# A change to a kernel

A Trainium2 kernel in raw Bass. Each change is traced through the code before it is run; then its result is given, and at the end why.

## The inputs

From the reference program:

~~~python
kernel_name = 'mk_prb_d1_jaxref_r4_03d047'
~~~

The reference program's inputs, by name, type and shape:

~~~text
L0_attn_x: float32 [4, 1024, 256]
L0_attn_in_proj_w: float32 [1024, 256]
L0_attn_conv_w: float32 [512, 1, 4]
L0_attn_conv_b: float32 [512]
L0_attn_x_proj_w: float32 [544, 512]
L0_attn_dt_proj_w: float32 [512, 512]
L0_attn_dt_proj_b: float32 [512]
L0_attn_A_log: float32 [512, 16]
L0_attn_D: float32 [512]
L0_attn_out_proj_w: float32 [256, 512]
L0_ffn_Wr: float32 [256, 32]
L0_ffn_br: float32 [32]
L0_ffn_Wg_s: float32 [256, 128]
L0_ffn_bg_s: float32 [128]
L0_ffn_Wu_s: float32 [256, 128]
L0_ffn_bu_s: float32 [128]
L0_ffn_Wd_s: float32 [128, 256]
L0_ffn_bd_s: float32 [256]
L0_ffn_Wg: float32 [32, 256, 128]
L0_ffn_bg: float32 [32, 128]
L0_ffn_Wu: float32 [32, 256, 128]
L0_ffn_bu: float32 [32, 128]
L0_ffn_Wd: float32 [32, 128, 256]
L0_ffn_bd: float32 [32, 256]
~~~

## The kernel

This version passes the check below. Parts that the changes do not touch are left out, as marked.

~~~python
from contextlib import ExitStack
import concourse.bass as bass
from concourse import mybir
F32 = mybir.dt.float32
F32R = mybir.dt.float32r
I32 = mybir.dt.int32
U32 = mybir.dt.uint32
ALU = mybir.AluOpType
ACT = mybir.ActivationFunctionType
AX = mybir.AxisListType
P = 128
BATCH, SEQ, DM = 4, 1024, 256
TOKENS = BATCH * SEQ
T = 512
TT = T // P
CHUNKS = TOKENS // T
HALVES = SEQ // T
KM = DM // P
DI = 512
G = DI // P
NS = 16
TAPS = 4
PAD = TAPS - 1
NE = 32
TOPK = 8
NI = 128
LN_EPS, SUM_EPS = 1e-5, 1e-9
BELOW_ALL = -3.3e38
W0, ONE_COL, ID_COL = DM, DM + NE, DM + NE + 1
ROW = DM + NE + 2
# ... lines 31 to 34 left out
SURE = TOKENS * TOPK // P
TURNED = 2
ALL_STEPS = CHUNKS * NS
TURNED_STEPS = TURNED * NS
SPREAD_PER_STEP = 8
FIRST_MOE = 38
GU_COLS = 4 * NI
# ... lines 42 to 53 stand in the diff
def wait(eng, semaphore, value):
    if value > 0:
        eng.wait_ge(semaphore, value)
def build_program(nc, io):
    with ExitStack() as ctx:
        def sb(name, shape, dt=F32):
            return ctx.enter_context(nc.sbuf_tensor(name, shape, dt))
# ... lines 61 to 65 left out
        dt_fused = sb("dt_fused", [P, G, DI])
# ... lines 67 to 82 left out
        ident = sb("ident", [P, P])
# ... lines 84 to 88 left out
        token_ids = sb("token_ids", [P, CHUNKS * TT + 1], I32)
        slot_of = sb("slot_of", [P, CHUNKS * TT * TOPK], U32)
# ... lines 91 to 97 stand in the diff
        chosen = chosen_b[:, 0:CHUNKS * TT * NE].rearrange("p (i e) -> p i e", e=NE)
        b_all = [chosen_b[:, i * T:(i + 1) * T] for i in range(3)]
        stats = sb("stats", [P, 2, TT, 6])
        mean_var = sb("mean_var", [P, 2, TT, 2])
        var_eps = sb("var_eps", [P, 2, TT])
        rstd = sb("rstd", [P, 2, TT])
# ... lines 104 to 131 left out
        raw_rows = rows + [u_flat[:, i * TT * ROW:(i + 1) * TT * ROW].rearrange("p (t r) -> p t r", r=ROW)
# ... lines 133 to 136 left out
        o_tok = [scratch[:, i, :].rearrange("p (t d) -> p t d", d=DM) for i in range(2)]
        area = sb("area", [P, 6912])
        w_tile = [area[:, i * W_COLS:(i + 1) * W_COLS] for i in range(W_RING)]
        at = W_RING * W_COLS
        xgT = [area[:, at + i * 512:at + (i + 1) * 512].rearrange("p (k t) -> p k t", k=KM) for i in range(2)]
        at += 1024
        gate_tanh = [area[:, at + i * 256:at + (i + 1) * 256] for i in range(2)]
        at += 512
        gated = area[:, at:at + 256]
        at += 256
        hid = [area[:, at + i * 256:at + (i + 1) * 256] for i in range(2)]
# ... lines 148 to 155 stand in the diff
        place = area[:, 3072:4096].rearrange("p (i e) -> p i e", e=NE)
        const = area[:, 4096:4096 + 578]
        before_row, trash, lane = const[:, 0:P], const[:, P:P + NE], const[:, 160:161]
        expert_no, tile_no = const[0:2 * NE, 161:162], const[0:2 * NE, 162:162 + TILES]
        all_ones = area[:, 4736:4864]
        count_f = area[:, 4864:4896]
# ... lines 162 to 176 left out
        x_w, dt_wT = y[0], y[1]
        p_h = [bank("p_h0"), bank("p_h1")]
        p_u = [bank("p_u0"), bank("p_u1")]
        p_side = bank("p_side")
        p_x = bank("p_x")
        p_gu = bank("p_gu")
# ... lines 183 to 191 stand in the diff
            counted tot scan_mask upto before r_count r_int r_tiles r_tf r_cum r_before r_first r_next r_end r_valid
            place0 place1 place masked slots slot_of spare spare_d spare_m bounds bound_t bound_cols past_upto
            expert_of eid tile_expert
            filled got xnT past_in past_out x_taken conv0 conv conv_tanh xs_sig xs2 z_tanh z_gate sh_tanh sh_sig
            sp_abs  sp_e sp_back sp_rest sp_added sp_ln delta du du_t yz o_tok
# ... lines 197 to 208 stand in the diff
            (shared_w[:, :], io["shared_w"]), (down_b[:, :], io["down_b"]),
            (conv_w[:, :, :], io["conv_w"]), (conv_b[:, :], io["conv_b"]), (dt_b[:, :], io["dt_b"]),
            (a_neg[:, :], io["a_log"]), (half_d[:, :], io["skip_d"]),
            (shared_gb[:, :], io["shared_gb"]), (shared_ub[:, :], io["shared_ub"]),
        ]
        const_loads = [
# ... lines 215 to 240 left out
        turn = {}
        for c_at in range(-1, CHUNKS + 1):
# ... lines 243 to 249 left out
        def alone(table, c, first, behind):
            for s, place_no in sorted(table):
# ... lines 252 to 280 stand in the diff
            return sum(m // NS % 2 == 0 for m in range(n))
# ... lines 282 to 300 stand in the diff
                sp.wait_ge(S["ids"], j + 1)
                sp.dma_start(row_store[j * T:(j + 1) * T, :].rearrange("(t p) r -> p t r", p=P), raw_rows[j % 4])\
                  .then_inc(S["row_kept"], 16)
            def load_x_row(tgt):
                sp.wait_ge(S["row_kept"], 16 * (tgt + 1))
                if tgt > 0:
                    sp.wait_ge(S["filled"], turn["wT", tgt - 1] + 1)
                sp.dma_start(x_row[:, :, :], row_store[tgt * T:(tgt + 1) * T, :].rearrange("(t p) r -> p t r", p=P))\
                  .then_inc(S["x_row"], 16)
            def load_back(j):
                sp.wait_ge(S["row_kept"], 16 * CHUNKS)
                if j >= 2:
                    sp.wait_ge(S_spread[j % 2], 16 * TT * TOPK * (j // 2))
                sp.dma_start(rows[j % 2], row_store[j * T:(j + 1) * T, :].rearrange("(t p) r -> p t r", p=P))\
                  .then_inc(S_row_back[j % 2], 16)
            def keep_b(tgt):
                sp.wait_ge(S["got"], turn["bc", tgt] + 1)
                sp.dma_start(b_store[tgt], x_pad[0][0:NS, 0:T]).then_inc(S["b_kept"], 16)
            def load_b(n):
                k = n % 3
                sp.wait_ge(S["b_kept"], 16 * (n // NS - TURNED + 1))
                if n - 3 >= TURNED_STEPS:
                    sp.wait_ge(S["uP"], 2 * (n - 3 - TURNED_STEPS + 1))
                else:
                    sp.wait_ge(S["masked"], 1)
                sp.dma_start(b_all[k], b_store[n // NS, n % NS:n % NS + 1, :].broadcast_to([P, T]))\
                  .then_inc(S_b[k], 16)
            def load_pair(q):
                if q == 0:
                    sp.wait_ge(S["spread_spare"], 16 * NE)
                    for k in range(2):
                        sp.wait_ge(S_spread[k], 16 * TT * TOPK * (CHUNKS // 2))
# ... lines 333 to 342 stand in the diff
                    w = tile % W_RING
                    if tile >= W_RING:
# ... lines 345 to 370 stand in the diff
                    load_x_row(c + 1)
                if n % 4 == 1 and 2 <= (n - 1) // 4 < CHUNKS:
# ... lines 373 to 375 left out
                if TURNED_STEPS <= n + 2 < ALL_STEPS:
                    load_b(n + 2)
                if pairs_in(n + 1)[:1] == [0]:
                    load_pair(0)
                    load_pair(1)
# ... lines 381 to 387 stand in the diff
            pool.memset(ones_row[:, :], 1.0).then_inc(S["c_pool"], 1)
            pool.memset(no_past[:, :, :], 0.0).then_inc(S["c_pool"], 1)
            pool.memset(spare_row[:, 0:ID_COL], 0.0).then_inc(S["c_pool"], 1)
            pool.wait_ge(S["consts"], 16 * len(const_loads))
            pool.tensor_copy(spare_row[:, ID_COL:ROW].bitcast(I32), token_ids[:, CHUNKS * TT:]).then_inc(S["c_pool"], 1)
            for k in range(4):
                pool.memset(raw_rows[k][:, :, ONE_COL:ID_COL], 1.0).then_inc(S["c_pool"], 1)
            def make_rstd(j):
                k = j % 2
                pool.wait_ge(S["mean_var"], TT * (j + 1))
                wait(pool, S["rstd"], j - 1)
                pool.tensor_scalar(var_eps[:, k, :], mean_var[:, k, :, 1], LN_EPS, None, ALU.add)\
                    .then_inc(S["var_eps"], 1)
                pool.wait_ge(S["var_eps"], j + 1)
                wait(pool, S["xn"], TT * (j - 1))
                pool.tensor_tensor(rstd[:, k, :], var_eps[:, k, :], minus_half[:, :], ALU.pow).then_inc(S["rstd"], 1)
            def number_rows(j):
                if j >= 4:
                    pool.wait_ge(S["row_kept"], 16 * (j - 3))
                pool.tensor_copy(raw_rows[j % 4][:, :, ID_COL].bitcast(I32), token_ids[:, j * TT:(j + 1) * TT])\
                    .then_inc(S["ids"], 1)
            def gate_x(g):
                def work(tgt):
                    pool.wait_ge(S["xs_sig"], G * tgt + g + 1)
                    pool.tensor_tensor(xs2[:, g, :], xs2[:, g, :], conv[:, g, :], ALU.mult).then_inc(S["xs2"], 1)
                return work
            def softplus_rest(g):
                def work(tgt):
# ... lines 416 to 420 left out
                    pool.wait_ge(S["got"], turn[f"dt{g}", tgt] + 1)
                    pool.tensor_tensor(delta[tgt % 2][:, g, :], delta[tgt % 2][:, g, :], sp_back[g % 2][:, :], ALU.add)\
                        .then_inc(S["sp_added"], 1)
                return work
# ... lines 425 to 434 stand in the diff
                (8, 1): [("pre", gate_x(0))], (8, 2): [("pre", gate_x(1))],
                (9, 1): [("pre", gate_x(2))], (9, 2): [("pre", gate_x(3))],
# ... lines 437 to 439 left out
            def spread(at):
                tile, k = divmod(at, TOPK)
                j, t = divmod(tile, TT)
                if at == 0:
                    pool.wait_ge(S["slot_of"], 1)
                    pool.wait_ge(S["spare_tiles"], 16)
# ... lines 446 to 450 left out
            def spread_spare(e):
                if e == 0:
                    pool.wait_ge(S["spare"], 1)
                pool.indirect_dma_start(
                    slot_store[:, :], bass.IndirectOffsetOnAxis(ap=spare_slot[:, e:e + 1], axis=0),
                    spare_row[:, :], None).then_inc(S["spread_spare"], 16)
            def spread_some(n):
                for at in range(SPREAD_PER_STEP * n, SPREAD_PER_STEP * (n + 1)):
                    if at < NE:
                        spread_spare(at)
                    elif at < NE + CHUNKS * TT * TOPK:
# ... lines 462 to 473 stand in the diff
                if n == TURNED_STEPS:
                    pool.wait_ge(S["u"], G * TURNED_STEPS)
                if half == 0:
                    pool.wait_ge(S_b[k], 16 * b_loads(n))
                pool.wait_ge(S["du"], 2 * c + half + 1)
# ... lines 479 to 497 left out
            for n in range(ALL_STEPS):
# ... lines 499 to 509 left out
                if n + 1 < ALL_STEPS and not turned((n + 1) // NS):
                    make_u(n + 1, 1)
                q = down_pair(n, 0)
                if q is not None:
# ... lines 514 to 519 stand in the diff
        def _(act):
            def copy_xT(j):
                k = j % 2
                act.wait_ge(S["turned"], j + 1)
                wait(act, S["routed"], j - 1)
                for i in range(KM):
                    act.activation(xT32[k][:, i, :], (p_h, p_u)[k][i][:, :], ACT.Copy).then_inc(S["xT"], 1)
            def router_exp(j):
                act.wait_ge(S["logits"], j + 1)
                wait(act, S["aff"], j)
                act.activation(aff_e[:, :, :], logits[:, :, :], ACT.Exp, scale=-1.0).then_inc(S["aff_e"], 1)
# ... lines 531 to 572 left out
            def take_x(g):
                def work(tgt):
# ... lines 575 to 579 left out
                    if g == 0 and tgt >= 1:
                        act.wait_ge(S["filled"], turn["bcT", tgt - 1] + 1)
                        if tgt > TURNED:
                            act.wait_ge(S["b_kept"], 16 * (tgt - TURNED))
                    source = no_past if tgt % HALVES == 0 else past
                    wait(act, S["past_out"], n - g)
                    act.activation(tile[:, 0:PAD], source[:, g, :], ACT.Copy).then_inc(S["past_in"], 1)
                    act.wait_ge(S["filled"], turn[f"x{g}", tgt] + 1)
                    act.activation(tile[:, PAD:PAD + T], p_side[:, :], ACT.Copy).then_inc(S["got"], 1)
                    act.wait_ge(S["got"], turn[f"x{g}", tgt] + 1)
                    act.wait_ge(S["past_in"], n + 1)
                    if tgt >= 1:
                        act.wait_ge(S["du"], 2 * tgt)
# ... lines 593 to 599 stand in the diff
                return work
            def tanh_conv(g):
                def work(tgt):
                    n = G * tgt + g
                    act.wait_ge(S["conv"], (TAPS - 1) * (n + 1))
                    if tgt >= 1:
                        act.wait_ge(S["filled"], turn["Dx3", tgt - 1] + 1)
                        act.wait_ge(S["du"], 2 * tgt)
                    act.activation(xs2[:, g, :], conv[:, g, :], ACT.Tanh, scale=0.5).then_inc(S["conv_tanh"], 1)
# ... lines 609 to 667 left out
            }
            def make_uT(n, t):
                c, s = divmod(n, NS)
                m = TT * n + t
                if m == 0:
                    act.wait_ge(S["row_kept"], 16 * CHUNKS)
                if t == 0:
                    act.wait_ge(S["got"], turn["duT3", c] + 1)
                if m >= U_SLOTS:
                    act.wait_ge(S["u"], G * ((m - U_SLOTS) // TT + 1))
                act.activation(u_area[:, m % U_SLOTS, :], du[:, t, :], ACT.Copy, scale=bcT[c % 2][:, t, s:s + 1])\
                   .then_inc(S["uT"], 1)
            def make_decay(n, g):
# ... lines 681 to 684 left out
                wait(act, S["scan"], m - 1)
                target = decay_sb[:, g % 2, :] if turned(c) else p_u[g % 2][:, :]
                act.activation(target, delta[c % 2][:, g, :], ACT.Exp, scale=a_neg[:, s * G + g:s * G + g + 1])\
                   .then_inc(S["decay"], 1)
            def gate(q):
                act.wait_ge(S["gu"], q + 1)
                wait(act, S["gated"], q - 1)
                act.activation(gate_tanh[q % 2], p_gu[:, 0:2 * NI], ACT.Tanh, scale=0.5).then_inc(S["gate_tanh"], 1)
            def take_xg(q):
                act.wait_ge(S["x_turned"], q + 1)
                wait(act, S["gu"], q - 1)
# ... lines 696 to 706 stand in the diff
                if r == 2:
                    a_exp()
                if 0 <= r - 2 < CHUNKS:
                    router_exp(r - 2)
                if r in MEANWHILE:
                    alone(table, -1, *MEANWHILE[r])
# ... lines 713 to 765 left out
        def _(dve):
            def constants():
# ... lines 768 to 777 left out
                dve.tensor_scalar(down_b[0:NE, :], down_b[0:NE, :], 2.0, None, ALU.mult).then_inc(S["c_dve"], 1)
                dve.tensor_scalar(a_neg[:, :], a_neg[:, :], -1.0, None, ALU.mult).then_inc(S["c_dve"], 1)
                dve.wait_ge(S["c_dve"], 2)
                dve.wait_ge(S["ident"], 16)
                for g in range(G):
                    dve.tensor_scalar(diag_d[:, g, :], ident[:, :], half_d[:, g:g + 1], None, ALU.mult)\
                       .then_inc(S["c_dve"], 1)
                dve.wait_ge(S["consts"], 16 * len(const_loads))
                dve.tensor_copy(expert_b[:, :], expert_b_raw).then_inc(S["c_dve"], 1)
                dve.wait_ge(S["c_dve"], 13)
                low = slice(NE, 2 * NE)
# ... lines 789 to 806 stand in the diff
                    dve.bn_aggr(mean_var[:, k, t, :], stats[:, k, t, :]).then_inc(S["mean_var"], 1)
            def norm(j):
                k = j % 2
                dve.wait_ge(S["rstd"], j + 1)
# ... lines 811 to 817 stand in the diff
                dve.wait_ge(S["routed"], j + 1)
                wait(dve, S["aff_e"], j)
                wait(dve, S["chosen"], j)
                dve.tensor_copy(logits[:, :, :], bank_at[:, 0:TT * NE].rearrange("p (t e) -> p t e", e=NE))\
                   .then_inc(S["logits"], 1)
            def choose(j):
                dve.wait_ge(S["logits"], j + 1)
                wait(dve, S["without_top"], TT * j)
# ... lines 826 to 835 left out
            def weigh(j):
# ... lines 837 to 847 left out
                dve.tensor_reduce(aff_sum[:, :], aff_top[:, :, :], AX.X, ALU.add).then_inc(S["aff_sum"], 1)
                dve.wait_ge(S["aff_sum"], j + 1)
                dve.tensor_scalar(aff_sum[:, :], aff_sum[:, :], SUM_EPS, None, ALU.add).then_inc(S["aff_sum_eps"], 1)
# ... lines 851 to 853 left out
                dve.scalar_tensor_tensor(
                    out=raw_rows[j % 4][:, :, W0:W0 + NE], in0=aff_top[:, :, :], scalar=0.5,
                    in1=aff_inv[:, :].rearrange("p (t o) -> p t o", o=1).broadcast_to([P, TT, NE]),
                    op0=ALU.mult, op1=ALU.mult).then_inc(S["weight"], 1)
# ... lines 858 to 865 stand in the diff
                dve.wait_ge(S["tot"], 2)
                dve.wait_ge(S["scan_mask"], 3)
                dve.tensor_tensor_scan(upto.rearrange("p e i -> p (e i)"), fresh.rearrange("p e i -> p (e i)"),
                                       totals.rearrange("p e i -> p (e i)"), 0.0, ALU.mult, ALU.add)\
# ... lines 870 to 873 left out
                dve.tensor_tensor(totals, upto, totals, ALU.subtract).then_inc(S["before"], 1)
# ... lines 875 to 983 left out
            def delta_x(half):
                def work(tgt):
# ... lines 986 to 992 left out
                    target = du_turned if turned(tgt) else du
# ... lines 994 to 1041 left out
            def gated_up(q):
                dve.wait_ge(S["gate_tanh"], q + 1)
                wait(dve, S["hid"], q)
                dve.scalar_tensor_tensor(out=gated, in0=gate_tanh[q % 2], scalar=1.0, in1=p_gu[:, 0:2 * NI],
                                         op0=ALU.add, op1=ALU.mult).then_inc(S["gated"], 1)
                dve.wait_ge(S["gated"], q + 1)
                wait(dve, S["down"], q - 1)
                dve.tensor_tensor(hid[q % 2], gated, p_gu[:, 2 * NI:4 * NI], ALU.mult).then_inc(S["hid"], 1)
            for r in range(ROUNDS):
# ... lines 1051 to 1053 left out
                    norm(r - 1)
                if r == 2:
# ... lines 1056 to 1063 stand in the diff
                    choose(r - 2)
                if r in MEANWHILE:
                    alone(table, -1, *MEANWHILE[r])
            route()
            alone(table, -1, *AFTER_ROUTING)
            for n in range(ALL_STEPS):
# ... lines 1070 to 1094 left out
        def _(pe):
            pe.wait_ge(S["ident"], 16)
            def turn_x(j):
                k = j % 2
                wait(pe, S["xT"], KM * (j - 1))
                for t in range(TT):
                    pe.wait_ge(S["xn"], TT * j + t + 1)
                    for i in range(KM):
                        mm = pe.transpose((p_h, p_u)[k][i][:, t * P:(t + 1) * P], raw_rows[j % 4][:, t, i * P:(i + 1) * P],
                                          ident[:, :])
                mm.then_inc(S["turned"], 1)
            def router(j):
                k = j % 2
                if j == 0:
                    pe.wait_ge(S["consts"], 16 * len(const_loads))
                    pe.wait_ge(S["c_pool"], 2)
                pe.wait_ge(S["xT"], KM * (j + 1))
                wait(pe, S["logits"], j - 1)
                for t in range(TT):
# ... lines 1114 to 1116 left out
                    mm = pe.matmul(out, ones_row[:, :], router_b[:, :], start=False, stop=True)
                mm.then_inc(S["routed"], 1)
# ... lines 1119 to 1127 stand in the diff
                pe.wait_ge(S["chosen"], CHUNKS)
                pe.wait_ge(S["scan_mask"], 1)
                pe.wait_ge(S["xT"], KM * CHUNKS)
                flat = chosen.rearrange("p i e -> p (i e)")
                for banks, left in ((p_u, all_ones), (p_h, before_row)):
                    for i in range(2):
                        pe.matmul(banks[i][:, :], left, flat[:, i * T:(i + 1) * T], start=True, stop=True)                          .then_inc(S["counted"], 1)
            def find_experts():
                pe.wait_ge(S["bounds"], 6)
                pe.wait_ge(S["logits"], CHUNKS)
                for i in range(2):
                    mm = pe.transpose(p_gu[0:2 * NE, i * P:(i + 1) * P], bounds[:, i, :], ident[:, :])
                mm.then_inc(S["bound_t"], 1)
# ... lines 1141 to 1146 stand in the diff
                    begin(f"Dx{t}", tgt)
                    for g in range(G):
                        mm = pe.matmul(p_side[:, g * P:(g + 1) * P], xs2[:, g, t * P:(t + 1) * P], diag_d[:, g, :],
                                       start=True, stop=True)
                    mm.then_inc(S["filled"], 1)
                return work
            def turn_y(g):
                def work(tgt):
                    begin(f"yT{g}", tgt)
                    pe.wait_ge(S["y"], TT * NS * (tgt + 1))
                    for t in range(TT):
                        mm = pe.transpose(p_side[:, t * P:(t + 1) * P], y[tgt % 2][:, t, g * P:(g + 1) * P], ident[:, :])
                    mm.then_inc(S["filled"], 1)
                return work
            def out_proj(half, j):
                def work(tgt):
# ... lines 1163 to 1169 left out
                    for g in range(G):
                        mm = pe.matmul(out, z_gate[:, g, mine], out_w[:, g, :], start=False, stop=(g == G - 1))
# ... lines 1172 to 1174 left out
            def in_proj(name, m):
                def work(tgt):
                    begin(f"{name}", tgt)
                    for k in range(KM):
                        mm = pe.matmul(p_side[:, :], in_w[:, k, m * P:(m + 1) * P], xnT[:, k, :],
# ... lines 1180 to 1182 left out
            def shared(name, i):
                def work(tgt):
                    begin(name, tgt)
                    for k in range(KM):
                        at = (2 * i + k) * NI
                        mm = pe.matmul(p_side[:, :], shared_w[:, at:at + NI], xnT[:, k, :],
# ... lines 1189 to 1191 left out
            def turn_xn(k):
                def work(tgt):
                    begin(f"xnT{k}", tgt)
                    pe.wait_ge(S["x_row"], 16 * (tgt + 1))
                    for t in range(TT):
                        mm = pe.transpose(p_side[:, t * P:(t + 1) * P], x_row[:, t, k * P:(k + 1) * P], ident[:, :])
                    mm.then_inc(S["filled"], 1)
                return work
            def turn_w(tgt):
                begin("wT", tgt)
                for t in range(TT):
                    mm = pe.transpose(p_side[0:NE + 1, t * P:(t + 1) * P], x_row[:, t, W0:W0 + NE + 1], ident[:, :])
                mm.then_inc(S["filled"], 1)
            def b_and_c(part):
                def work(tgt):
# ... lines 1207 to 1210 left out
                    for g in range(2 * part, 2 * part + 2):
                        mm = pe.matmul(p_side[0:2 * NS, :], bc_w[:, g, :], xs2[:, g, :],
# ... lines 1213 to 1216 left out
            def turn_bc(tgt):
                begin("bcT", tgt)
                for t in range(TT):
                    mm = pe.transpose(p_side[:, t * 2 * NS:(t + 1) * 2 * NS], bc_sb[:, t * P:(t + 1) * P],
                                      ident[0:2 * NS, 0:2 * NS])
                mm.then_inc(S["filled"], 1)
            def dt_proj(m, part):
                def work(tgt):
# ... lines 1225 to 1228 left out
                    for g in range(2 * part, 2 * part + 2):
                        mm = pe.matmul(p_side[:, :], dt_fused[:, g, m * P:(m + 1) * P], xs2[:, g, :],
# ... lines 1231 to 1234 left out
            def turn_du(t):
                def work(tgt):
                    begin(f"duT{t}", tgt)
                    pe.wait_ge(S["du"], 2 * (tgt + 1))
                    for g in range(G):
                        mm = pe.transpose(p_side[:, g * P:(g + 1) * P], du_turned[:, g, t * P:(t + 1) * P], ident[:, :])
# ... lines 1241 to 1262 left out
            def turn_h(n, t):
                pe.wait_ge(S["scan"], G * (n + 1))
                wait(pe, S["y"], TT * n + t - 1)
                for g in range(G):
                    mm = pe.transpose(p_h[t % 2][:, g * P:(g + 1) * P], h[n % 2][:, g, t * P:(t + 1) * P], ident[:, :])
                mm.then_inc(S["hT"], 1)
            def turn_u(n, g):
                m = G * n + g
                pe.wait_ge(S["uT"], TT * (n + 1))
                wait(pe, S["scan"], m - 1)
                for t in range(TT):
                    slot = (TT * n + t) % U_SLOTS
                    mm = pe.transpose(p_u[g % 2][:, t * P:(t + 1) * P], u_area[:, slot, g * P:(g + 1) * P], ident[:, :])
# ... lines 1276 to 1282 stand in the diff
                        mm = pe.transpose(p_x[:, i * 2 * P + j * P:i * 2 * P + (j + 1) * P],
                                          xt[k][:, j, i * P:(i + 1) * P], ident[:, :])
                mm.then_inc(S["x_turned"], 1)
            def gate_up(q, j):
                if j == 0:
                    pe.wait_ge(S["xgT"], q + 1)
                    wait(pe, S["hid"], q)
# ... lines 1290 to 1296 left out
                for i in range(2):
                    for k in range(KM):
                        at = (2 * i + k) * NI
                        mm = pe.matmul(p_gu[:, i * 2 * NI + j * P:i * 2 * NI + (j + 1) * P], w[:, at:at + NI],
                                       xgT[q % 2][:, k, j * P:(j + 1) * P], start=False,
                                       stop=(j == 1 and i == 1 and k == 1), skip_group_check=True)
                if j == 1:
                    mm.then_inc(S["gu"], 1)
            def down(q):
                pe.wait_ge(S["hid"], q + 1)
                wait(pe, S["y_rows"], 2 * q)
                for j in range(2):
                    mm = pe.matmul(p_dn[:, j * DM:(j + 1) * DM], hid[q % 2][:, j * P:(j + 1) * P],
                                   w_tile[(2 * q + j) % W_RING][:, GU_COLS:W_COLS], start=True, stop=True)
                mm.then_inc(S["down"], 1)
            for r in range(ROUNDS):
# ... lines 1313 to 1320 stand in the diff
            find_experts()
            alone(table, -1, *AFTER_ROUTING)
            turn_u(0, 0)
            turn_u(0, 1)
            for n in range(ALL_STEPS):
# ... lines 1326 to 1413 left out
    feed, io = {}, {}
# ... lines 1415 to 1417 left out
        io[name] = nc.dram_tensor(f"in_{name}", v.shape, mybir.dt.from_np(v.dtype), kind="ExternalInput").ap()
# ... lines 1419 to 1422 left out
~~~

## The check

Each version is built for the chip and then run in the instruction-level simulator with its race detector on. The run must end, and the outputs must be finite and agree with the reference within bounds. A version can fail by a data race, a semaphore race, a deadlock, NaN or inf, wrong values, a read of memory that it has not written, or a refusal by the build. The simulator fills memory that was never written with NaN and refuses most reads of bytes that still belong to an earlier tile. The race detector takes semaphore waits and drains, with what follows from them, as order. Queue order serves between TensorE's matmuls and transposes, except in the row-tile case below; on another engine it does not order a compute instruction's write after an earlier compute instruction's read, whatever the distance. It also counts as data races, when nothing orders them, two engines on one PSUM bank and 32-partition quadrant, reads included; two matmuls from different row tiles of one tiling mode into one bank and quadrant; and two Pool instructions in which different Q7 cores both read or both write the same 16 partitions, the cores being counted from each operand's start partition. A wait on an engine's compute instruction covers its earlier compute instructions. Most reads of SBUF or PSUM bytes last written under another tensor's name are refused, padding included.

## Change 1, to the kernel above

~~~diff
--- before.py
+++ after.py
@@ -42,12 +42,14 @@
 W_COLS = GU_COLS + DM
 W_RING = 6
 X_RING = 4
+COL_RING = 8
+LAST_MOE = 122
 U_SLOTS = 6
 U_HALVES = 3
 def turned(c):
     return c < TURNED
 def pairs_in(n):
-    span = ALL_STEPS - 1 - FIRST_MOE
+    span = LAST_MOE - FIRST_MOE
     at = min(max(n - FIRST_MOE, 0), span)
     upto = min(max(n + 1 - FIRST_MOE, 0), span)
     return list(range(at * PAIRS // span, upto * PAIRS // span))
@@ -91,7 +93,8 @@
         spare_slot = sb("spare_slot", [P, NE], U32)
         row_ring = sb("row_ring", [P, 2, TT, ROW])
         rows = [row_ring[:, i, :, :] for i in range(2)]
-        xt = [row_ring[:, i // 2, 2 * (i % 2):2 * (i % 2) + 2, :] for i in range(X_RING)]
+        ring_flat = row_ring[:, :, :, :].rearrange("p a t r -> p (a t r)")
+        xt = [ring_flat[:, i * 2 * DM:(i + 1) * 2 * DM].rearrange("p (t d) -> p t d", d=DM) for i in range(X_RING)]
         x_row = sb("x_row", [P, TT, ROW])
         spare_row = sb("spare_row", [P, ROW])
         chosen_b = sb("chosen_b", [P, 3 * T])
@@ -148,8 +151,9 @@
         at += 512
         assert at == 6912
         y_rows = [sb(f"y_rows{i}", [P, 2, DM]) for i in range(2)]
-        w_col = sb("w_col", [P, X_RING, 2])
-        x_ln = [area[:, i * 1024:(i + 1) * 1024].rearrange("p (t d) -> p t d", d=DM) for i in range(2)]
+        w_col = sb("w_col", [P, COL_RING, 2])
+        token_of = sb("token_of", [P, COL_RING, 2])
+        x_ln = [area[:, i * 1024:(i + 1) * 1024].rearrange("p (t d) -> p t d", d=DM) for i in range(4)]
         totals = area[:, 0:1024].rearrange("p (e i) -> p e i", e=NE)
         upto = area[:, 1024:2048].rearrange("p (e i) -> p e i", e=NE)
         fresh = area[:, 2048:3072].rearrange("p (e i) -> p e i", e=NE)
@@ -183,9 +187,11 @@
         p_dn = bank("p_dn")
         row_store = nc.dram_tensor("row_store", [TOKENS, ROW], F32).ap()
         slot_store = nc.dram_tensor("slot_store", [XROWS, ROW], F32).ap()
+        odd_sum = nc.dram_tensor("odd_sum", [TOKENS + P, DM], F32).ap()
         b_store = nc.dram_tensor("b_store", [CHUNKS, NS, T], F32).ap()
         names = """setup ident factors consts out_ready spare_tiles row_kept row_back0 row_back1 x_row b_kept
-            x_ln0 x_ln1 b0 b1 b2 xt0 xt1 xt2 xt3 w0 w1 w2 w3 w4 w5 spread0 spread1 spread_spare added
+            x_ln0 x_ln1 x_ln2 x_ln3 b0 b1 b2 xt0 xt1 xt2 xt3 w0 w1 w2 w3 w4 w5 col0 col1 col2 col3 col4 col5 col6 col7 no0 no1 no2 no3 no4 no5 no6 no7
+            spread0 spread1 spread_spare added0 added1 zeroed
             c_pool c_dve c_act fused fused_kept
             stats mean_var var_eps rstd xn turned xT routed logits aff_e top without_top chosen aff_d aff aff_top
             aff_sum aff_sum_eps aff_inv weight ids
@@ -197,12 +203,15 @@
             uT u uP decay scan hT y h_kept
             x_turned xgT gu gate_tanh gated hid down y_rows""".split()
         S = {n: sem("s_" + n) for n in names}
-        S_x_ln = [S["x_ln0"], S["x_ln1"]]
+        S_x_ln = [S[f"x_ln{i}"] for i in range(4)]
         S_spread = [S["spread0"], S["spread1"]]
         S_row_back = [S["row_back0"], S["row_back1"]]
         S_b = [S["b0"], S["b1"], S["b2"]]
         S_xt = [S[f"xt{i}"] for i in range(X_RING)]
         S_w = [S[f"w{i}"] for i in range(W_RING)]
+        S_col = [S[f"col{i}"] for i in range(COL_RING)]
+        S_no = [S[f"no{i}"] for i in range(COL_RING)]
+        S_added = [S["added0"], S["added1"]]
         block = ctx.enter_context(nc.Block())
         setup_loads = [
             (in_w[:, :, :], io["in_wT"]), (bc_w[:, :, :], io["bc_wT"]), (out_w[:, :, :], io["out_wT"]),
@@ -252,29 +261,32 @@
                 if first <= s < behind:
                     beside(table, c, s, place_no)
         ROUNDS = CHUNKS + 3
-        MEANWHILE = {5: (6, 7), 6: (7, 8), 7: (8, 10), 8: (10, 11), 9: (11, 12), 10: (12, 13)}
-        AFTER_ROUTING = (13, 16)
+        MEANWHILE = {4: (6, 7), 5: (7, 8), 6: (8, 10), 7: (10, 11), 8: (11, 12), 9: (12, 13), 10: (13, 15)}
+        AFTER_ROUTING = (15, 16)
         def gu_pair(n, at):
             here = pairs_in(n)
             return here[at] if 0 <= n < ALL_STEPS and at < len(here) else None
         def down_pair(n, at):
-            if n == ALL_STEPS - 1 and at == 0:
+            if n == LAST_MOE and at == 0:
                 return PAIRS - 1
             q = gu_pair(n, at)
             return q - 1 if q else None
-        adds_before, adds_before_out, adds = {}, {}, 0
+        adds_before, adds_before_out, adds = {}, {}, [0, 0]
         for n_at in range(ALL_STEPS):
             c_at, s_at = divmod(n_at, NS)
             for half, q in enumerate((down_pair(n_at - 1, 1), down_pair(n_at, 0))):
                 if q is not None:
-                    adds_before[2 * q], adds_before[2 * q + 1] = adds, adds + 1
-                    adds += 2
+                    for j in range(2):
+                        adds_before[2 * q + j] = adds[j]
+                        adds[j] += 1
                 if s_at == 3 + half and c_at >= 1:
-                    adds_before_out[c_at - 1, half] = adds
-                    adds += 1
+                    adds_before_out[c_at - 1, half] = adds[0]
+                    adds[0] += 1
+        adds_before_odd = adds[0]
+        adds[0] += 1
         for half in range(2):
-            adds_before_out[CHUNKS - 1, half] = adds
-            adds += 1
+            adds_before_out[CHUNKS - 1, half] = adds[0]
+            adds[0] += 1
         def b_loads(n):
             return sum(m % 3 == n % 3 for m in range(TURNED_STEPS, n + 1))
         def h_kept_before(n):
@@ -282,19 +294,21 @@
         @block.sync
         def _(sp):
             def load_x(j):
-                if j >= 2:
-                    sp.wait_ge(S["xn"], TT * (j - 1))
-                sp.dma_start(x_ln[j % 2], io["x"][j * T:(j + 1) * T, :].rearrange("(t p) d -> p t d", p=P))\
-                  .then_inc(S_x_ln[j % 2], 16)
+                if j >= 4:
+                    sp.wait_ge(S["xn"], TT * (j - 3))
+                sp.dma_start(x_ln[j % 4], io["x"][j * T:(j + 1) * T, :].rearrange("(t p) d -> p t d", p=P))\
+                  .then_inc(S_x_ln[j % 4], 16)
             load_x(0)
+            sp.dma_start(ident[:, :], io["ident"]).then_inc(S["ident"], 16)
             load_x(1)
-            sp.dma_start(ident[:, :], io["ident"]).then_inc(S["ident"], 16)
             for dst, src in const_loads:
                 sp.dma_start(dst, src).then_inc(S["consts"], 16)
+            load_x(2)
+            sp.dma_start(x_w[:, :, :], io["x_w"]).then_inc(S["factors"], 16)
+            sp.dma_start(dt_wT[:, :, :], io["dt_wT"]).then_inc(S["factors"], 16)
+            load_x(3)
             for dst, src in setup_loads:
                 sp.dma_start(dst, src).then_inc(S["setup"], 16)
-            sp.dma_start(x_w[:, :, :], io["x_w"]).then_inc(S["factors"], 16)
-            sp.dma_start(dt_wT[:, :, :], io["dt_wT"]).then_inc(S["factors"], 16)
             def keep_rows(j):
                 sp.wait_ge(S["c_pool"], 9)
                 sp.wait_ge(S["weight"], j + 1)
@@ -333,10 +347,10 @@
                     sp.wait_ge(S["spare_tiles"], 16)
                     sp.wait_ge(S["tile_expert"], 1)
                 if q >= X_RING:
-                    sp.wait_ge(S["added"], 16 * (adds_before[2 * (q - X_RING) + 1] + 1))
-                k = q % X_RING
-                source = slot_store[2 * q * P:(2 * q + 2) * P, :].rearrange("(t p) r -> p t r", p=P)
-                sp.dma_start(xt[k], source).then_inc(S_xt[k], 16)
+                    sp.wait_ge(S["x_turned"], q - X_RING + 1)
+                slots = slot_store[2 * q * P:(2 * q + 2) * P, :].rearrange("(t p) r -> p t r", p=P)
+                sp.dma_start(xt[q % X_RING], slots[:, :, 0:DM]).then_inc(S_xt[q % X_RING], 16)
+                k = q % COL_RING
                 for j in range(2):
                     tile = 2 * q + j
                     expert = sp.value_load(tile_expert[0:1, tile:tile + 1], min_val=0, max_val=NE - 1)
@@ -345,26 +359,34 @@
                         sp.wait_ge(S["down"], (tile - W_RING) // 2 + 1)
                     sp.dma_start(w_tile[w], io["expert_w"][bass.ds(expert, 1), :, :].rearrange("o p c -> p (o c)"))\
                       .then_inc(S_w[w], 16)
+                    if j == 0 and q >= COL_RING:
+                        sp.wait_ge(S["y_rows"], 2 * (q - COL_RING) + 2)
                     sp.dma_start(w_col[:, k, j:j + 1], slot_store[tile * P:(tile + 1) * P, bass.ds(expert + W0, 1)],
-                                 allow_slow_non_contiguous=True)\
-                      .then_inc(S_xt[k], 16)
+                                 allow_slow_non_contiguous=True).then_inc(S_col[k], 16)
+                if q >= COL_RING:
+                    for j in range(2):
+                        sp.wait_ge(S_added[j], 16 * (adds_before[2 * (q - COL_RING) + j] + 1))
+                sp.dma_start(token_of[:, k, :], slots[:, :, ID_COL], allow_slow_non_contiguous=True)\
+                  .then_inc(S_no[k], 16)
             for r in range(ROUNDS):
-                if r == 0:
-                    sp.dma_start(io["out"][0:TOKENS, :], io["x"][:, :]).then_inc(S["out_ready"], 16)
-                    sp.dma_start(io["out"][TOKENS:TOKENS + P, :], io["x"][0:P, :]).then_inc(S["out_ready"], 16)
+                if r >= 3:
+                    keep_rows(r - 3)
+                if 4 <= r + 3 < CHUNKS:
+                    load_x(r + 3)
+                if r == 3:
+                    load_x_row(0)
+                if r == 6:
                     sp.wait_ge(S["c_pool"], 5)
-                    sp.wait_ge(S["consts"], 16 * len(const_loads))
                     tail = slot_store[SURE * P:SLOTS, :].rearrange("(k p) r -> p k r", p=P)
                     sp.dma_start(tail, spare_row[:, :].rearrange("p (o r) -> p o r", o=1)
                                  .broadcast_to([P, TILES - SURE, ROW])).then_inc(S["spare_tiles"], 16)
-                if r >= 3:
-                    keep_rows(r - 3)
-                if 2 <= r + 1 < CHUNKS:
-                    load_x(r + 1)
-                if r == 3:
-                    load_x_row(0)
             load_back(0)
             load_back(1)
+            sp.dma_start(io["out"][0:TOKENS, :], io["x"][:, :]).then_inc(S["out_ready"], 16)
+            sp.dma_start(io["out"][TOKENS:TOKENS + P, :], io["x"][0:P, :]).then_inc(S["out_ready"], 16)
+            sp.dma_start(odd_sum[:, :].rearrange("(k p) d -> p k d", p=P),
+                         spare_row[:, 0:DM].rearrange("p (o d) -> p o d", o=1)
+                         .broadcast_to([P, CHUNKS * TT + 1, DM])).then_inc(S["zeroed"], 16)
             for n in range(ALL_STEPS):
                 c, s = divmod(n, NS)
                 if s == 1 and c + 1 < CHUNKS:
@@ -381,7 +403,7 @@
                 for q in pairs_in(n):
                     if q + 2 < PAIRS:
                         load_pair(q + 2)
-            sp.wait_ge(S["added"], 16 * adds)
+            sp.wait_ge(S["added0"], 16 * adds[0])
         @block.gpsimd
         def _(pool):
             pool.memset(minus_half[:, :], -0.5).then_inc(S["c_pool"], 1)
@@ -425,10 +447,10 @@
             def add_out(half):
                 def work(tgt):
                     pool.wait_ge(S["got"], turn[f"out{half}", tgt] + 1)
-                    wait(pool, S["added"], 16 * adds_before_out[tgt, half])
+                    wait(pool, S["added0"], 16 * adds_before_out[tgt, half])
                     first = tgt * T + 2 * half * P
                     target = io["out"][first:first + 2 * P, :].rearrange("(t p) d -> p t d", p=P)
-                    pool.dma_start(target, o_tok[half], accum_op=ALU.add).then_inc(S["added"], 16)
+                    pool.dma_start(target, o_tok[half], accum_op=ALU.add).then_inc(S["added0"], 16)
                 return work
             table = {
                 (3, 1): [("post", add_out(0))], (4, 2): [("post", add_out(1))],
@@ -462,12 +484,23 @@
                         spread(at - NE)
             def add_tile(tile):
                 q, j = divmod(tile, 2)
+                k = q % COL_RING
                 pool.wait_ge(S["y_rows"], tile + 1)
-                pool.wait_ge(S["out_ready"], 32)
-                wait(pool, S["added"], 16 * adds_before[tile])
+                if q == 0:
+                    pool.wait_ge(S["out_ready"], 32)
+                    pool.wait_ge(S["zeroed"], 16)
+                wait(pool, S_added[j], 16 * adds_before[tile])
+                if j == 0:
+                    pool.wait_ge(S_no[k], 16 * (q // COL_RING + 1))
                 pool.indirect_dma_start(
-                    io["out"], bass.IndirectOffsetOnAxis(ap=xt[q % X_RING][:, j, ID_COL:ROW].bitcast(U32), axis=0),
-                    y_rows[q % 2][:, j, :], None, compute_op=ALU.add).then_inc(S["added"], 16)
+                    (io["out"], odd_sum)[j][:, :],
+                    bass.IndirectOffsetOnAxis(ap=token_of[:, k, j:j + 1].bitcast(U32), axis=0),
+                    y_rows[q % 2][:, j, :], None, compute_op=ALU.add).then_inc(S_added[j], 16)
+            def add_odd_sum():
+                pool.wait_ge(S["added0"], 16 * adds_before_odd)
+                pool.wait_ge(S["added1"], 16 * adds[1])
+                flat = [t[0:TOKENS, :].rearrange("(a b) d -> a (b d)", b=8) for t in (io["out"], odd_sum)]
+                pool.dma_start(flat[0], flat[1], accum_op=ALU.add).then_inc(S["added0"], 16)
             def make_u(n, half):
                 c, k = n // NS, n % 3
                 m = 2 * n + half
@@ -514,6 +547,7 @@
                     add_tile(2 * q)
                     add_tile(2 * q + 1)
                 beside(table, c, s, 2)
+            add_odd_sum()
             add_out(0)(CHUNKS - 1)
             add_out(1)(CHUNKS - 1)
         @block.scalar
@@ -593,7 +627,7 @@
                         if turned(tgt - 1):
                             act.wait_ge(S["filled"], turn["duT3", tgt - 1] + 1)
                     if tgt >= 2 and g < 2:
-                        act.wait_ge(S["added"], 16 * (adds_before_out[tgt - 2, g] + 1))
+                        act.wait_ge(S["added0"], 16 * (adds_before_out[tgt - 2, g] + 1))
                     act.activation(conv[:, g, :], tile[:, 0:T], ACT.Identity, scale=conv_w[:, g, 0:1],
                                    bias=conv_b[:, g:g + 1]).then_inc(S["conv0"], 1)
                     act.activation(past[:, g, :], tile[:, T:T + PAD], ACT.Copy).then_inc(S["past_out"], 1)
@@ -696,11 +730,12 @@
                 act.activation(xgT[q % 2].rearrange("p k t -> p (k t)"), p_x[:, :], ACT.Copy).then_inc(S["xgT"], 1)
             def take_down(q):
                 act.wait_ge(S["down"], q + 1)
+                act.wait_ge(S_col[q % COL_RING], 32 * (q // COL_RING + 1))
                 for j in range(2):
                     if q >= 2:
-                        act.wait_ge(S["added"], 16 * (adds_before[2 * q - 4 + j] + 1))
+                        act.wait_ge(S_added[j], 16 * (adds_before[2 * q - 4 + j] + 1))
                     act.activation(y_rows[q % 2][:, j, :], p_dn[:, j * DM:(j + 1) * DM], ACT.Copy,
-                                   scale=w_col[:, q % X_RING, j:j + 1]).then_inc(S["y_rows"], 1)
+                                   scale=w_col[:, q % COL_RING, j:j + 1]).then_inc(S["y_rows"], 1)
             for r in range(ROUNDS):
                 if 0 <= r - 1 < CHUNKS:
                     copy_xT(r - 1)
@@ -789,18 +824,15 @@
                 dve.tensor_tensor(expert_b[low, :], expert_b_raw[low, :], expert_b[low, :].bitcast(F32), ALU.subtract)\
                    .then_inc(S["c_dve"], 1)
                 dve.memset(all_ones, 1.0).then_inc(S["scan_mask"], 1)
-                dve.memset(fresh, 1.0).then_inc(S["scan_mask"], 1)
-                dve.wait_ge(S["scan_mask"], 2)
-                dve.memset(fresh[:, :, 0:1], 0.0).then_inc(S["scan_mask"], 1)
             def keep_fused(g):
                 dve.wait_ge(S["fused"], g + 1)
-                dve.tensor_scalar(dt_fused[:, g, :], p_dn[:, :], 0.5, None, ALU.mult).then_inc(S["fused_kept"], 1)
+                dve.tensor_scalar(dt_fused[:, g, :], (p_dn, p_side)[g % 2][:, :], 0.5, None, ALU.mult).then_inc(S["fused_kept"], 1)
             def norm_stats(j):
                 k = j % 2
-                dve.wait_ge(S_x_ln[k], 16 * (j // 2 + 1))
+                dve.wait_ge(S_x_ln[j % 4], 16 * (j // 4 + 1))
                 wait(dve, S["mean_var"], TT * (j - 1))
                 for t in range(TT):
-                    dve.bn_stats(stats[:, k, t, :], x_ln[k][:, t, :]).then_inc(S["stats"], 1)
+                    dve.bn_stats(stats[:, k, t, :], x_ln[j % 4][:, t, :]).then_inc(S["stats"], 1)
                 dve.wait_ge(S["stats"], TT * (j + 1))
                 wait(dve, S["xn"], TT * (j - 1))
                 for t in range(TT):
@@ -811,7 +843,7 @@
                 if j >= 4:
                     dve.wait_ge(S["row_kept"], 16 * (j - 3))
                 for t in range(TT):
-                    dve.tensor_scalar(raw_rows[j % 4][:, t, 0:DM], x_ln[k][:, t, :], mean_var[:, k, t, 0:1], rstd[:, k, t:t + 1],
+                    dve.tensor_scalar(raw_rows[j % 4][:, t, 0:DM], x_ln[j % 4][:, t, :], mean_var[:, k, t, 0:1], rstd[:, k, t:t + 1],
                                       ALU.subtract, ALU.mult).then_inc(S["xn"], 1)
             def take_logits(j):
                 bank_at = (p_gu, p_x)[j % 2]
@@ -858,8 +890,11 @@
             def route():
                 by_tile = totals.rearrange("p e i -> p i e")
                 half_tiles = CHUNKS * TT // 2
+                dve.wait_ge(S["xn"], CHUNKS * TT)
+                dve.memset(fresh, 1.0).then_inc(S["scan_mask"], 1)
+                dve.wait_ge(S["scan_mask"], 2)
+                dve.memset(fresh[:, :, 0:1], 0.0).then_inc(S["scan_mask"], 1)
                 dve.wait_ge(S["counted"], 4)
-                dve.wait_ge(S["xn"], CHUNKS * TT)
                 for i in range(2):
                     dve.tensor_copy(by_tile[:, i * half_tiles:(i + 1) * half_tiles, :],
                                     p_u[i][:, :].rearrange("p (i e) -> p i e", e=NE)).then_inc(S["tot"], 1)
@@ -1056,8 +1091,9 @@
                     constants()
                 if 0 <= r - 2 < CHUNKS:
                     take_logits(r - 2)
-                if 3 <= r < 3 + G:
-                    keep_fused(r - 3)
+                if 2 <= r <= 3:
+                    keep_fused(2 * r - 4)
+                    keep_fused(2 * r - 3)
                 if 0 <= r - 3 < CHUNKS:
                     weigh(r - 3)
                 if 0 <= r - 2 < CHUNKS:
@@ -1119,9 +1155,9 @@
             def fuse(g):
                 if g == 0:
                     pe.wait_ge(S["factors"], 32)
-                wait(pe, S["fused_kept"], g)
+                wait(pe, S["fused_kept"], g - 1)
                 for j in range(G):
-                    mm = pe.matmul(p_dn[:, :], x_w[:, j, g * P:(g + 1) * P], dt_wT[:, j, :],
+                    mm = pe.matmul((p_dn, p_side)[g % 2][:, :], x_w[:, j, g * P:(g + 1) * P], dt_wT[:, j, :],
                                    start=(j == 0), stop=(j == G - 1))
                 mm.then_inc(S["fused"], 1)
             def count_pairs():
@@ -1141,6 +1177,8 @@
                 pe.wait_ge(S["expert_of"], 1)
                 pe.matmul(p_x[0:1, 0:TILES], expert_no, expert_of[:, :].bitcast(F32), start=True, stop=True)                  .then_inc(S["eid"], 1)
             def begin(name, tgt):
+                if turn[name, tgt] == 0:
+                    pe.wait_ge(S["fused_kept"], G)
                 wait(pe, S["got"], turn[name, tgt])
             def skip_x(t):
                 def work(tgt):
@@ -1276,7 +1314,7 @@
                 mm.then_inc(S["u"], 1)
             def turn_tokens(q):
                 k = q % X_RING
-                pe.wait_ge(S_xt[k], 48 * (q // X_RING + 1))
+                pe.wait_ge(S_xt[k], 16 * (q // X_RING + 1))
                 wait(pe, S["xgT"], q)
                 for i in range(KM):
                     for j in range(2):
@@ -1313,8 +1351,9 @@
                 if 0 <= r - 1 < CHUNKS:
                     turn_x(r - 1)
                     router(r - 1)
-                if 3 <= r < 3 + G:
-                    fuse(r - 3)
+                if 1 <= r <= 2:
+                    fuse(2 * r - 2)
+                    fuse(2 * r - 1)
                 if r in MEANWHILE:
                     alone(table, -1, *MEANWHILE[r])
             count_pairs()
~~~

### Trace

1. Hunks in diff order.
 - Constants: COL_RING 8, LAST_MOE 122, and span becomes 84.
 - `xt`: packed 512-column slots in `row_ring`.
 - `w_col` grows to 8 slots and `token_of` is new. `x_ln` has four slots in `area[0:4096]`.
 - DRAM `odd_sum` and the new semaphores: `col*`, `no*`, `added0/1`, `zeroed`, `x_ln2/3`.
 - MEANWHILE starts at round 4. The add counts are split by parity.
 - SP: load order, `load_pair` waits, tail fill moved to r=6, output copy moved after `load_back(1)`.
 - Pool: `add_tile`, `add_odd_sum`. ACT: `take_x`, `take_down`.
 - DVE: `fresh` memsets moved, `keep_fused` in two banks, `norm_stats`/`norm` with slot j%4.
 - PE: `fuse` in two banks, `begin` with a new wait, `turn_tokens` waiting for 16.

2. x_ln ring. Loads 0 to 3 carry no wait.
 - r=1 issues load_x(4) after xn≥4, r=2 issues 5 after 8, r=3 issues 6 after 12, r=4 issues 7 after 16.
 - norm(0) in DVE round 1 gives xn 4, and its reads follow the bn_stats reads on the same engine. Slot 0 is free for load 4.
 - The DVE wait is 16*(j//4+1): 16 for j=0..3, 32 for j=4..7. Each slot's second increment comes after its first wait.

3. Do slots 2 and 3 collide with `fresh` (2048:3072) or `place` (3072:4096)? The memsets of `fresh` now follow `dve.wait_ge(S["xn"], CHUNKS * TT)`. `const` starts at 4096, exactly where x_ln[3] ends. `scan_mask` still counts 1 (all_ones), 2, 3, and PE's wait for 1 needs only all_ones. The location of `expert_b_raw` is left out.

4. fuse and keep_fused.
 - PE r=1 runs fuse(0) into p_dn and fuse(1) into p_side. At r=2, fuse(2) waits fused_kept≥1 and fuse(3) waits ≥2.
 - DVE r=2 does keep 0 and 1, and r=3 does 2 and 3. The bank of g is released by keep(g-2), which is count g-1.
 - Does DVE r=2 need anything behind PE's fuse(2)? `take_logits(0)` needs router(0), which precedes fuse(0). No cycle.
 - The first p_side job has turn 0 and waits fused_kept≥4. Later jobs follow on PE's queue. PE r=4 reaches it after DVE r=3 has finished keep(3).
 - The factors load has no wait ahead of it.

5. Earlier MEANWHILE. Slot 6 at r=4 needs x_row(0). SP r=3 does keep_rows(0), which needs weight 1 from DVE r=3, then load_x(6), which needs xn 12 from DVE r=3, then load_x_row(0). All come before PE r=4. Slots 13 and 14 move to r=10. Their work buffers are partly left out, so aliasing cannot be judged there.

6. load_pair with real numbers: TILES is 288, so PAIRS is 144.
 - `xt`: 4*512=2048 of 2320 columns. Overlap with `rows` is covered because load_pair(0) waits for all spreads.
 - q=4 waits x_turned≥1, the last reader of slot 0. The token numbers have left the slot, so nothing else reads it.
 - `w_col` q=8 waits y_rows≥2, ACT's two reads of pair 0. `token_of` q=8 waits both adds of pair 0.
 - ACT waits S_col 32 per trip, for two DMAs. Pool waits S_no 16 per trip. PE waits S_xt 16 per trip. Each reuse is gated by the consumer, so no second trip can fill a first count.
 - At the step of pair q, SP loads q+2 and needs x_turned q-1, down through pair q-1, and adds of pair q-6. All belong to earlier work, so no cycle shows.

7. Step accounting. For n=122, at and upto are both 84, so pairs_in is empty. n=121 ends at 144. down_pair(121,·) gives at most pair 142, and down_pair(122,0)=143. Pool runs `down_pair(n-1,1)` then `down_pair(n,0)`, the order of the count loop.

8. Adds. Even tiles and add_out share added0, each waiting the running total. Odd tiles wait added1 in series. `add_odd_sum` waits both totals and takes one added0 count before the last two add_outs, whose counts include it. SP ends on the full added0. `odd_sum` has 33*128 rows, and the fill has CHUNKS*TT+1=33 blocks of zeros from `spare_row`, seen complete by c_pool≥5. Pad tokens fall in the last 128 rows. `zeroed` is waited before the first odd add. The count of semaphores grows by about twenty.

9. Output copy moved late. add_out(0) at n=19 has count 0, so no `out_ready` wait shows on it, and none showed before the change either. The copies now precede load_back(2), issued at n=9, whose data Pool needs for row chunk 2 at about n=12 (4 steps of spares, then 4 per chunk). A wait on a later SP DMA therefore still stands before n=19. The Trainium skill's DMA page says DMAs of one issuer do not complete in order, so this is not a strict order. It holds only if the check counts a wait as covering earlier DMAs of that issuer.

10. Tail fill moved to r=6. `spread_spare(0)` waits only `spare`, while `spare_tiles` is waited in spread(0) and load_pair(0). Pads of the last experts lie past tile 256, so both write slot_store there. Before, DVE's row_kept 64 wait for keep_rows(3) came after the r=0 tail on SP's queue; now keep_rows(3) is issued at r=6 ahead of the tail. Later keep_rows(4) to (7) follow it, and ACT waits row_kept 128 at n=0. Whether Pool depends on that before its first spare spread is in left-out lines. Both writes carry the same spare_row, so values before `ID_COL` cannot differ. Only a race report is possible.

11. The dropped consts wait: c_pool 5 comes from the Pool copy, itself behind `S["consts"]`. That closes it.

12. Weighing. Rings, counts and banks trace through. The riskiest access is the tail fill against spread_spare, possible as a race but not settled by printed lines; the out copy against add_out is next. The riskiest access closed by a line is the `fresh` memset over x_ln[2], by the moved xn wait. A pass is the likelier forecast, with a data race as the alternative.

Verdict before the run: it passes the check (chance of passing: 63 in 100).

### Result

The version was refused by the build.

~~~text
AssertionError: dma_start(accum_op=add): each DMA descriptor would accumulate 16384 source elements, over the DGE compute engine's limit of 2048 (NEURON_ISA_TPB_DMA_MAX_CCE_ELEMENT); on TRN2 such a descriptor aborts, hangs or returns wrong sums. Pass max_dma_last_dim=8192 (bytes) or smaller to split the rows.
  line 1459, in kernel: build_program(nc, io)
  line 407, in build_program: @block.gpsimd
  line 550, in _: add_odd_sum()
  line 503, in add_odd_sum: pool.dma_start(flat[0], flat[1], accum_op=ALU.add).then_inc(S["added0"], 16)
~~~

## Trying a fix

The build stops at `pool.dma_start(flat[0], flat[1], accum_op=ALU.add)` in `add_odd_sum`: each descriptor would accumulate 16384 source elements against a limit of 2048. Change 1 added that DMA. Its `rearrange` with `b=8` and `DM` 256 gives rows of 8 * 256 = 2048 elements, exactly the limit. Both sides are contiguous in DRAM, however, so successive rows touch; most likely they are merged and cut again into runs of 16384 fp32 elements, which is 64 KiB. The view's shape therefore does not bound the descriptor. A repair has to bound it at 2048 * 4 = 8192 bytes on the DMA itself, the bound that the message names. The other accumulating DMAs printed, in `add_out` and `add_tile`, take rows of 256 elements from SBUF and need no bound.

~~~diff
--- before.py
+++ after.py
@@ -501,5 +501,5 @@
                 pool.wait_ge(S["added1"], 16 * adds[1])
                 flat = [t[0:TOKENS, :].rearrange("(a b) d -> a (b d)", b=8) for t in (io["out"], odd_sum)]
-                pool.dma_start(flat[0], flat[1], accum_op=ALU.add).then_inc(S["added0"], 16)
+                pool.dma_start(flat[0], flat[1], accum_op=ALU.add, max_dma_last_dim=8192).then_inc(S["added0"], 16)
             def make_u(n, half):
                 c, k = n // NS, n % 3
~~~

With the bound, 4096 * 256 elements become 512 runs of 2048, the allowed size, and the completion count stays 16, so every wait on `added0` holds. The values added are unchanged. The refusal came before any simulation, so a second fault may have been hidden: the output copy against the first `add_out`, which has no `out_ready` wait, or the tail fill against the spare spreads. Those two keep the chance moderate. Chance of passing: 66 in 100.

The patched version failed with a semaphore race.

~~~text
SemaphoreRace: DVE (I-15246) waits for semaphore $106 s_row_kept >= 32, which can be met by SP (I-91) (incremented it to 32) and also by SP (I-97) (incremented it to 48): on hardware the wait may pass after either.
~~~

### A second try, on top of the first

The build now succeeds, so the first fault is gone; it hid another. DVE's wait for `row_kept` 32, most likely in `norm(5)`, may pass at 48, because nothing orders the increment of `keep_rows(2)` after that of `keep_rows(1)`. `keep_rows(2)` needs `weight` 3 from DVE round 5. Before the change, `norm_stats(5)` in that round waited for `load_x(5)`, issued behind `keep_rows(1)`, and that apparently covered it. The change's `load_x(r + 3)` issues that load at round 2, ahead of `keep_rows(1)`. Each `keep_rows(j)` needs its own wait for the earlier ones, `16 * j`, which serves every reader of the count. Two moved DMAs lost borrowed order likewise, it seems: the tail fill before `spread_spare`, and the output copies before the first `add_out`. Each gets its own wait.

~~~diff
--- before.py
+++ after.py
@@ -314,4 +314,5 @@
                 sp.wait_ge(S["weight"], j + 1)
                 sp.wait_ge(S["ids"], j + 1)
+                wait(sp, S["row_kept"], 16 * j)
                 sp.dma_start(row_store[j * T:(j + 1) * T, :].rearrange("(t p) r -> p t r", p=P), raw_rows[j % 4])\
                   .then_inc(S["row_kept"], 16)
@@ -448,4 +449,6 @@
                 def work(tgt):
                     pool.wait_ge(S["got"], turn[f"out{half}", tgt] + 1)
+                    if tgt == 0 and half == 0:
+                        pool.wait_ge(S["out_ready"], 32)
                     wait(pool, S["added0"], 16 * adds_before_out[tgt, half])
                     first = tgt * T + 2 * half * P
@@ -474,4 +477,5 @@
                 if e == 0:
                     pool.wait_ge(S["spare"], 1)
+                    pool.wait_ge(S["spare_tiles"], 16)
                 pool.indirect_dma_start(
                     slot_store[:, :], bass.IndirectOffsetOnAxis(ap=spare_slot[:, e:e + 1], axis=0),
~~~

Every increment of `row_kept` now comes after all earlier ones, so no wait for 32, 48 or 64 can be met by a later store. The added waits count all increments issued so far, and those DMAs wait for nothing on Pool's later work, so no deadlock shows. The remaining risk is another order borrowed from the early loads, such as the setup loads that now follow `load_x(3)`, or aliasing of the earlier `MEANWHILE` slots in left-out lines. Chance of passing: 70 in 100.

The patched version passed the check.

The build and the race detector accept the patched version, which was not run on a chip. The wait for `16 * j` cures the `row_kept` race and gives up overlap between successive row stores. "Two moved DMAs lost borrowed order likewise" is too strong, at least for the output copies: by step 9, `load_back(2)` still follows them. "Each `keep_rows(j)` needs its own wait" is too strong as well: for `j` = 1 the wait adds nothing, since `load_x_row(0)` has already made SP wait for 16. The round of `norm_stats(5)` and the covering order were guessed from left-out lines.

## Why change 1 failed

The first rule is in the message and on the Trainium skill's DMA page, which gives 2048 elements as trn2's maximum for the DMA's inline reduce unit. Before the change, the printed accumulating DMAs carried rows of 256 elements. That contiguous rows are joined is inferred from the message's 16384 elements against the view's 2048. The refusal comes while the program is being built, so no program exists.

The second fault is one of counting. An increment that a wait did not count is safe when it is ordered after the wait or after the increments that the wait counted; the store of `keep_rows(2)` was ordered after neither. The Trainium skill's DMA page explains the danger: the engines of one DMA finish independently, so two DMAs in flight on one semaphore can fill its count together. `norm(5)` could then write `raw_rows[1]` while `keep_rows(1)` still reads it. Before the change, SP issued `load_x(j)` in round `j - 1`, from `j` = 4 on after `keep_rows(j - 4)`, so `load_x(5)` came after `keep_rows(1)`; `load_x(r + 3)` on the four-slot ring issues it two rounds earlier, ahead of that store. That DVE's wait for this load covered the store is inferred, since the call of `norm_stats` is left out.

The trace in hindsight. Step 8 dealt with `add_odd_sum` only through its waits ("waits both totals and takes one added0 count") and did not examine the operands of `pool.dma_start(flat[0], flat[1], accum_op=ALU.add)`. No step worked out what one descriptor of this DMA would carry, and step 12 did not consider a refusal by the build.

Step 2 checked the second fault's ground from one side only. It showed that each `x_ln` slot is free and that its own count is safe, but did not ask which other counts had relied on the old place of the loads. `row_kept` takes an increment from every `keep_rows(j)`, while `norm(j)` waits for part of the total. Step 12's "Rings, counts and banks trace through" is therefore false for the count of `row_kept`. Its alternative was a data race, but the second run reported a semaphore race.

Steps 9 and 10 raised possible races: the late copy into `io["out"]` against `add_out`, and the tail fill against `spread_spare`. The patched version puts a wait on each, so its pass does not show whether either race was real. The second run stopped at `row_kept` and does not settle them. The counts in steps 6 to 8 hold on recounting.

To carry over. When a change adds an accumulating DMA between contiguous DRAM regions, compute the elements per descriptor after contiguous rows are joined, and compare that with the 2048-element limit; a rearranged view whose successive rows still touch does not cap it. When a change issues loads earlier, also look for partial counts on other semaphores that were ordered only through the loads' old place.
